# Recommender forward pass: field-aware pairwise interactions and a two-layer batch-normalised network

A Trainium2 kernel in raw Bass, and a series of changes to it. Each change is traced through the code, then its result is given.

The kernel walks 170 units, each a tile of at most 128 features for one half of the 1024 batch columns; `unit(j)` maps the first four units to tiles 0, 1, 0, 1 and halves 0, 0, 1, 1. GpSimd gathers embedding rows into three `gath` slots, the tensor engine forms dense products in `rps`, and the vector engine clips the products at zero and adds the two into `x`. The tensor engine transposes `x` into `tps`, the scalar and vector engines split that into `xhi` and `xlo`, and `layer1` accumulates three products per unit and hidden-layer half into four `acc` banks. Semaphores such as `x_done`, `t_done`, `hi_done`, `lo_done` and `mm_done` count units and order the reuse of slots. The tail normalises by batch statistics, runs the second layer and adds the factorization-machine terms.

## The inputs

The reference program's inputs, by name, type and shape:

~~~text
r_X_dense: float32 [1024, 13]
r_X_sparse: int32 [1024, 26]
L0_rec_fm1_emb: float32 [26000, 1]
L0_rec_bias: float32 [1]
L0_rec_fm1_dense_W: float32 [1, 13]
L0_rec_fm1_dense_b: float32 [1]
L0_rec_emb_tables: float32 [26, 26000, 16]
L0_rec_dense_W: float32 [10816, 13]
L0_rec_dense_b: float32 [10816]
L0_rec_W1: float32 [256, 10816]
L0_rec_b1: float32 [256]
L0_rec_g1: float32 [256]
L0_rec_beta1: float32 [256]
L0_rec_W2: float32 [128, 256]
L0_rec_b2: float32 [128]
L0_rec_g2: float32 [128]
L0_rec_beta2: float32 [128]
L0_rec_Wout: float32 [1, 128]
L0_rec_bout: float32 [1]
~~~

## The kernel

This version passes the check below.

~~~python
import concourse.bass as bass
from concourse import mybir
from contextlib import ExitStack
P = 128
B = 1024
NBT = B // P
HALF = NBT // 2
NPAIR = NBT // 2
HB = B // 2
F = 26
V = F * 1000
D_EMB = 16
ROW = F * D_EMB
TROW = ROW + 1
K1 = F * ROW
H1, H2 = 256, 128
NHT = H1 // P
NDENSE = 13
DR = NDENSE + 1
EPS = 1e-5
NKT = -(-K1 // P)
NU = 2 * NKT
PARTS = 3
SPLIT_K = PARTS * PARTS * DR
FM1_COL = K1
DW = K1 + 8
DXP = 8
D_FIRST = 8 * P
D1C = (DW - D_FIRST) // DXP
D_PIECE = D_FIRST
SQ = F // 2
SPLITS = (("d", 0, 2 * P), ("x", 0, HB), ("x", HB, B), ("d", 2 * P, D_FIRST))
REST_REM = (0, 3)
REST_PART = (1, 3)
NA, NX, NXT, NWRAW, NW = 3, 4, 4, 4, 4
KPC = 2
NCH = -(-NKT // KPC)
R_AHEAD, T_AHEAD = 4, 2
W_AHEAD = 8
TURN = 2 * KPC * NW
SPLIT_WAITS = {0: 2, 2: 3, 4: 4}
EARLY = 2
WARM_START = {0: 1, 1: 1}
H1_ACT, H1_DVE = ((0, 0), (0, 1), (1, 1)), ((1, 0),)
C_B1, C_G1, C_BETA1, C_B2, C_G2, C_BETA2, C_WOUT, C_BIAS, C_BOUT = 0, 2, 4, 6, 7, 8, 9, 10, 11
C_MASK, NPAR = 12, 16
def segments(kt):
    k, end, out = kt * P, min((kt + 1) * P, K1), []
    while k < end:
        f, c = divmod(k, ROW)
        n = min(end - k, ROW - c)
        out.append((f, c, k - kt * P, n))
        k += n
    return out
def width(kt):
    return min(P, K1 - kt * P)
def unit(j):
    return (j % 2, j // 2) if j < 4 else divmod(j, 2)
def first_unit(f):
    return 2 * (f * ROW // P)
def last_unit(f):
    return 2 * (((f + 1) * ROW - 1) // P) + 1
def fm2_pairs(v):
    out = []
    for f in range(1, F):
        a = first_unit(f)
        b = first_unit(f + 1) if f + 1 < F else NU
        if a <= v < b:
            n = b - a
            out += [(f, t) for t in range(-(-NPAIR * (v - a) // n), -(-NPAIR * (v - a + 1) // n))]
    return out
def pair_count(f, t):
    return (f - 1) * NPAIR + t + 1
def keeps_at(v):
    out = []
    if v == 3:
        out += [(0, 0), (0, 1)]
    for f, t in fm2_pairs(v - 1):
        if (t + 1) * 2 % HALF == 0:
            out.append((f, (t + 1) * 2 // HALF - 1))
    return out
def recommender(nc, table, w1t, x0, d0, d1, xs, params, w2t, parts, out):
    f32, f32r, bf16, i32 = mybir.dt.float32, mybir.dt.float32r, mybir.dt.bfloat16, mybir.dt.int32
    ALU = mybir.AluOpType
    ACT = mybir.ActivationFunctionType
    AX = mybir.AxisListType
    ctx = ExitStack()
    with ctx:
        def sb(name, shape, dt):
            return ctx.enter_context(nc.sbuf_tensor(name, shape, dt))
        def pb(name, shape, dt):
            return ctx.enter_context(nc.psum_tensor(name, shape, dt))
        def sem(name):
            return ctx.enter_context(nc.semaphore(name))
        gath = sb("gath", [P, NA, NBT, TROW], f32)
        kept = sb("kept", [P, NBT, SQ, SQ, D_EMB], f32)
        x = sb("x", [P, NX, HALF, P], f32)
        xhi = sb("xhi", [P, NXT, HB], f32r)
        xlo = sb("xlo", [P, NXT, HB], f32r)
        wraw = sb("wraw", [P, NWRAW, KPC * H1], f32)
        whi = sb("whi", [P, NW, KPC * H1], f32r)
        wlo = sb("wlo", [P, NW, KPC * H1], f32r)
        dense = sb("dense", [P, DW], bf16)
        xd = sb("xd", [P, B], bf16)
        prod = sb("prod", [P, 2, 2, (F - 1) * D_EMB], f32)
        fm2 = sb("fm2", [P, NBT, F - 1], f32)
        fm1 = sb("fm1", [P, F, NBT], f32)
        idx = sb("idx", [P, F, NBT], i32)
        par = sb("par", [P, NPAR], f32)
        w2 = sb("w2", [P, NHT, H2], f32)
        ident = sb("ident", [P, P], f32)
        stats = sb("stats", [P, NHT + 1, 2, 6], f32)
        mv = sb("mv", [P, NHT + 1, 2], f32)
        bn = sb("bn", [P, 9, NHT + 1], f32)
        fin = sb("fin", [P, 6, NBT], f32)
        warm = sb("warm", [P, 3], f32)
        kept_flat = kept[:].rearrange("p a b c d -> p (a b c d)")
        def room(at, n):
            return kept_flat[:, at:at + n]
        raw = {"x": room(0, B), "d": room(1024, D_FIRST)}
        rem = {"x": room(2048, B), "d": room(3072, D_FIRST)}
        head = {"x": room(4096, B // 2).bitcast(bf16), "d": room(4608, D_FIRST // 2).bitcast(bf16)}
        mid = {"x": room(5120, B // 2).bitcast(bf16), "d": room(5632, D_FIRST // 2).bitcast(bf16)}
        part = dense[:, D_FIRST:D_FIRST + PARTS * D1C].rearrange("p (j c) -> p j c", j=PARTS)
        left_at = D_FIRST + (PARTS + 1) * D1C // 2 * 2
        left = dense[:, left_at:left_at + 2 * D1C].bitcast(f32)
        xi = room(14336, F * NBT).bitcast(i32)
        of = room(14592, F * NBT).bitcast(i32)
        xf = room(14848, F * NBT)
        neg = room(15104, F * NBT)
        h1 = room(0, NHT * B).rearrange("p (t b) -> p t b", t=NHT)
        h2 = room(2048, B)
        acc = [[pb(f"acc{t}{g}", [P, HB], f32) for g in range(2)] for t in range(NHT)]
        rps = [pb(f"rps{i}", [P, HALF, P], f32) for i in range(2)]
        tps = [pb(f"tps{i}", [P, HB], f32) for i in range(2)]
        x0_in, d0_in, d1_in, xs_in, par_in, par2_in = (
            sem(n) for n in ("x0_in", "d0_in", "d1_in", "xs_in", "par_in", "par2_in"))
        idx_ready, offs_ready, part_ready, rest_ready, parts_out = (
            sem(n) for n in ("idx_ready", "offs_ready", "part_ready", "rest_ready", "parts_out"))
        head_done, rem_done, mid_done, split_done = (
            sem(n) for n in ("head_done", "rem_done", "mid_done", "split_done"))
        dense_in = sem("dense_in")
        w_in = [sem(f"w_in{i}") for i in range(NWRAW)]
        gathered = [[sem(f"gathered{i}_{g}") for g in range(2)] for i in range(NA)]
        ident0, ident_ready = sem("ident0"), sem("ident_ready")
        r_done, x_done, t_done, hi_done, lo_done, mm_done = (
            sem(n) for n in ("r_done", "x_done", "t_done", "hi_done", "lo_done", "mm_done"))
        whi_done, wlo_done = sem("whi_done"), sem("wlo_done")
        prod_done, acc_done, keep_done, fm1_done = sem("prod_done"), sem("acc_done"), sem("keep_done"), sem("fm1_done")
        last_done = sem("last_done")
        step_done, warm_ready, std_done, l2_done, h2_done, logit_done = (
            sem(n) for n in ("step_done", "warm_ready", "std_done", "l2_done", "h2_done", "logit_done"))
        h1_done = [[sem(f"h1_done{t}{g}") for g in range(2)] for t in range(NHT)]
        var_done, norm_done, sum_done, y_done, y_out = (
            sem(n) for n in ("var_done", "norm_done", "sum_done", "y_done", "y_out"))
        block = ctx.enter_context(nc.Block())
        def keep_count(f):
            return 2 * (f + 1)
        @block.sync
        def _(sp):
            sp.dma_start(xi, xs).then_inc(xs_in, 16)
            sp.dma_start(raw["x"][0:SPLIT_K, :], x0).then_inc(x0_in, 16)
            for c in range(NWRAW):
                if 1 <= c <= 2:
                    sp.wait_ge(gathered[0][c - 1], 16 * HALF)
                sp.dma_start(wraw[:, c, :], w1t[c]).then_inc(w_in[c], 16)
            sp.dma_start(w2[:], w2t).then_inc(par2_in, 16)
            def load_w(c):
                sp.wait_ge(wlo_done, c - NWRAW + 1)
                sp.dma_start(wraw[:, c % NWRAW, :], w1t[c]).then_inc(w_in[c % NWRAW], 16)
            load_w(NWRAW)
            sp.wait_ge(part_ready, PARTS)
            sp.dma_start(parts.rearrange("j r g c -> (r g) j c"), part[0:DR * DXP, :, :]).then_inc(parts_out, 16)
            sp.wait_ge(parts_out, 16)
            rows = parts.rearrange("j r g c -> (j r) (g c)")
            def load_dense(at, n):
                for i in range(PARTS):
                    to = slice(i * PARTS * DR, (i + 1) * PARTS * DR)
                    if isinstance(at, int):
                        dst, src = dense[to, at:at + n], rows[:, at - D_FIRST:at - D_FIRST + n]
                    else:
                        dst, src = dense[to, bass.ds(at, n)], rows[:, bass.ds(at - D_FIRST, n)]
                    sp.dma_start(dst, src).then_inc(dense_in, 16)
            load_dense(D_FIRST, D_PIECE)
            first = NWRAW + 3
            for c in range(NWRAW + 1, first):
                load_w(c)
            turns = (NCH - first) // NWRAW - 1
            with nc.sync.Fori(0, turns) as turn:
                base = turn * NWRAW
                for j in range(first, first + NWRAW):
                    sp.wait_ge(wlo_done, base + (j - NWRAW + 1))
                    sp.dma_start(wraw[:, j % NWRAW, :], w1t[bass.ds(base + j, 1)].rearrange("c p h -> p (c h)")).then_inc(
                        w_in[j % NWRAW], 16)
                sp.wait_ge(dense_in, turn * (16 * PARTS) + 16 * PARTS)
                load_dense(turn * D_PIECE + (D_FIRST + D_PIECE), D_PIECE)
            for c in range(first + turns * NWRAW, NCH):
                load_w(c)
            sp.wait_ge(dense_in, (turns + 1) * 16 * PARTS)
            at = D_FIRST + (turns + 1) * D_PIECE
            load_dense(at, DW - at)
            sp.wait_ge(y_done, 1)
            sp.dma_start(out, fin[:, 5, :]).then_inc(y_out, 16)
            sp.wait_ge(y_out, 16)
        @block.gpsimd
        def _(pool):
            nc.gpsimd.iota(of, pattern=[[V // F, F], [0, NBT]], base=0, channel_multiplier=0).then_inc(offs_ready, 1)
            nc.gpsimd.memset(ident[:], 0.0).then_inc(ident0, 1)
            pool.wait_ge(ident0, 1)
            nc.gpsimd.affine_select(out=ident[:], in_=ident[:], compare_op=ALU.not_equal, fill=1.0, base=0,
                                    pattern=[[-1, P]], channel_multiplier=1).then_inc(ident_ready, 1)
            chunk = 0
            pool.wait_ge(idx_ready, 1)
            for f in range(F + NA):
                if f == 1:
                    pool.wait_ge(idx_ready, 2)
                while chunk < NCH and (f >= F or KPC * 2 * chunk <= f * 2 * ROW // P - 5):
                    if chunk >= NW:
                        pool.wait_ge(mm_done, 2 * KPC * (chunk - NW + 1))
                    pool.wait_ge(whi_done, chunk + 1)
                    nc.gpsimd.tensor_tensor(wlo[:, chunk % NW, :], wraw[:, chunk % NWRAW, :],
                                            whi[:, chunk % NW, :].bitcast(f32), ALU.subtract).then_inc(wlo_done, 1)
                    chunk += 1
                if f >= NA:
                    old = f - NA
                    pool.wait_ge(x_done, last_unit(old) + 1)
                    pool.wait_ge(keep_done, keep_count(old))
                    nc.gpsimd.tensor_copy(fm1[:, old, :], gath[:, old % NA, :, ROW]).then_inc(fm1_done, 1)
                if f < F:
                    if f >= NA:
                        pool.wait_ge(fm1_done, f - NA + 1)
                    for t in range(NBT):
                        nc.gpsimd.indirect_dma_start(
                            gath[:, f % NA, t, :], None, table,
                            bass.IndirectOffsetOnAxis(ap=idx[:, f, t:t + 1], axis=0)).then_inc(gathered[f % NA][t // HALF], 16)
        @block.scalar
        def _(act):
            def make_whi(c):
                act.wait_ge(w_in[c % NWRAW], 16 * (c // NWRAW + 1))
                if c >= NW:
                    act.wait_ge(mm_done, 2 * KPC * (c - NW + 1))
                nc.scalar.copy(whi[:, c % NW, :], wraw[:, c % NWRAW, :]).then_inc(whi_done, 1)
            def accumulate(f, t):
                act.wait_ge(prod_done, pair_count(f, t))
                for i in range(2):
                    row = prod[:, pair_count(f, t) % 2, i, 0:f * D_EMB]
                    last = nc.scalar.activation(row, row, ACT.Copy, accum_out=fm2[:, 2 * t + i, f - 1:f])
                last.then_inc(acc_done, 1)
            def keep(f, g):
                tiles = slice(g * HALF, (g + 1) * HALF)
                src = gath[:, f % NA, tiles, 0:ROW].rearrange("p b (t d) -> p b t d", d=D_EMB)
                if f >= 1:
                    act.wait_ge(prod_done, pair_count(f, (g + 1) * HALF // 2 - 1))
                if f == 0:
                    act.wait_ge(gathered[0][g], 16 * HALF)
                    act.wait_ge(split_done, len(SPLITS))
                    act.wait_ge(idx_ready, 2)
                if f < SQ:
                    last = nc.scalar.copy(kept[:, tiles, f, :, :], src[:, :, SQ:F, :])
                    if f + 1 < SQ:
                        last = nc.scalar.copy(kept[:, tiles, f + 1:SQ, f, :], src[:, :, f + 1:SQ, :])
                elif f + 1 < F:
                    c = f - SQ
                    last = nc.scalar.copy(kept[:, tiles, c + 1:SQ, c, :], src[:, :, f + 1:F, :])
                else:
                    last = act.nop()
                last.then_inc(keep_done, 1)
            act.dma_start(par[:], params).then_inc(par_in, 16)
            act.dma_start(raw["d"][0:SPLIT_K, :], d0).then_inc(d0_in, 16)
            act.wait_ge(warm_ready, 1)
            nc.scalar.activation(warm[:, 1:2], warm[:, 0:1], ACT.Sqrt)
            def split_head(n):
                of_, a, b = SPLITS[n]
                act.wait_ge(x0_in if of_ == "x" else d0_in, 16)
                nc.scalar.copy(head[of_][0:SPLIT_K, a:b], raw[of_][0:SPLIT_K, a:b]).then_inc(head_done, 1)
            def split_mid(n):
                of_, a, b = SPLITS[n]
                act.wait_ge(rem_done, n + 1)
                nc.scalar.copy(mid[of_][0:SPLIT_K, a:b], rem[of_][0:SPLIT_K, a:b]).then_inc(mid_done, 1)
            def rest_part(j):
                if j == 0:
                    act.wait_ge(d1_in, 16)
                else:
                    act.wait_ge(rest_ready, j)
                nc.scalar.copy(part[0:DR * DXP, j, :], left[0:DR * DXP, :]).then_inc(part_ready, 1)
            split_head(0)
            split_head(1)
            split_mid(0)
            act.dma_start(left[0:DR * DXP, :], d1).then_inc(d1_in, 16)
            split_head(2)
            split_mid(1)
            split_mid(2)
            split_head(3)
            make_whi(0)
            rest_part(0)
            chunk = 1
            for s in range(-R_AHEAD, NU):
                u = s + T_AHEAD
                if 0 <= u < NU:
                    w = width(unit(u)[0])
                    act.wait_ge(t_done, u + 1)
                    if u >= NXT:
                        act.wait_ge(mm_done, u - NXT + 1)
                    nc.scalar.copy(xhi[0:w, u % NXT, :], tps[u % 2][0:w, :]).then_inc(hi_done, 1)
                if u == 0:
                    split_mid(3)
                while chunk < NCH and max(1 - T_AHEAD, 2 * KPC * chunk - W_AHEAD) <= s:
                    make_whi(chunk)
                    chunk += 1
                if s in REST_PART:
                    rest_part(1 + REST_PART.index(s))
                for f, g in keeps_at(s + R_AHEAD):
                    keep(f, g)
                for f, t in fm2_pairs(s + R_AHEAD - 1):
                    accumulate(f, t)
            act.wait_ge(var_done, 1)
            nc.scalar.activation(bn[:, 1, 0:NHT], bn[:, 0, 0:NHT], ACT.Sqrt).then_inc(std_done, 1)
            act.wait_ge(norm_done, 1)
            act.wait_ge(prod_done, pair_count(F - 1, NPAIR - 1))
            for t, g in H1_ACT:
                nc.scalar.activation(h1[:, t, g * HB:(g + 1) * HB], acc[t][g][:], ACT.Relu, bias=bn[:, 6, t:t + 1],
                                     scale=bn[:, 5, t:t + 1]).then_inc(h1_done[t][g], 1)
            act.wait_ge(var_done, 2)
            nc.scalar.activation(bn[:, 1, NHT:NHT + 1], bn[:, 0, NHT:NHT + 1], ACT.Sqrt).then_inc(std_done, 1)
            nc.scalar.activation(warm[:, 2:3], warm[:, 0:1], ACT.Sigmoid)
            act.wait_ge(norm_done, 2)
            for g in range(2):
                nc.scalar.activation(h2[:, g * HB:(g + 1) * HB], rps[g][:].rearrange("p a b -> p (a b)"), ACT.Relu,
                                     bias=bn[:, 6, NHT:NHT + 1], scale=bn[:, 5, NHT:NHT + 1]).then_inc(h2_done, 1)
            act.wait_ge(sum_done, 1)
            nc.scalar.activation(fin[:, 5, :], fin[:, 4, :], ACT.Sigmoid).then_inc(y_done, 1)
        @block.vector
        def _(dve):
            steps = [0]
            def link(ins):
                steps[0] += 1
                ins.then_inc(step_done, 1)
                dve.wait_ge(step_done, steps[0])
            nc.vector.memset(warm[:, 0:1], 1.0).then_inc(warm_ready, 1)
            def split_rem(n):
                of_, a, b = SPLITS[n]
                m = C_MASK + (0 if of_ == "x" else 2)
                dve.wait_ge(head_done, n + 1)
                nc.vector.scalar_tensor_tensor(
                    out=rem[of_][0:SPLIT_K, a:b], in0=head[of_][0:SPLIT_K, a:b], scalar=par[0:SPLIT_K, m:m + 1],
                    in1=raw[of_][0:SPLIT_K, a:b], op0=ALU.mult, op1=ALU.add).then_inc(rem_done, 1)
            def split_last(n):
                of_, a, b = SPLITS[n]
                m = C_MASK + (1 if of_ == "x" else 3)
                dve.wait_ge(mid_done, n + 1)
                nc.vector.scalar_tensor_tensor(
                    out={"x": xd, "d": dense}[of_][0:SPLIT_K, a:b], in0=mid[of_][0:SPLIT_K, a:b],
                    scalar=par[0:SPLIT_K, m:m + 1], in1=rem[of_][0:SPLIT_K, a:b], op0=ALU.mult,
                    op1=ALU.add).then_inc(split_done, 1)
            def rest_rem(j):
                dve.wait_ge(part_ready, j + 1)
                rows = left[0:DR * DXP, :]
                nc.vector.tensor_tensor(rows, rows, part[0:DR * DXP, j, :], ALU.subtract).then_inc(rest_ready, 1)
            dve.wait_ge(xs_in, 16)
            dve.wait_ge(offs_ready, 1)
            for a, b in ((0, NBT), (NBT, F * NBT)):
                link(nc.vector.tensor_tensor(xf[:, a:b], xi[:, a:b], of[:, a:b], ALU.add))
                link(nc.vector.tensor_scalar(neg[:, a:b], xf[:, a:b], 0.0, float(V), ALU.is_lt, ALU.mult))
                link(nc.vector.tensor_tensor(xf[:, a:b], xf[:, a:b], neg[:, a:b], ALU.add))
                nc.vector.tensor_scalar(idx[:].rearrange("p f t -> p (f t)")[:, a:b], xf[:, a:b], 0.0, float(V - 1),
                                        ALU.max, ALU.min).then_inc(idx_ready, 1)
            dve.wait_ge(par_in, 16)
            split_rem(0)
            split_rem(1)
            split_last(0)
            split_rem(2)
            split_last(1)
            split_last(2)
            def multiply(f, t):
                tiles = slice(2 * t, 2 * t + 2)
                a = gath[:, f % NA, tiles, 0:ROW].rearrange("p b (t d) -> p b t d", d=D_EMB)
                dve.wait_ge(keep_done, keep_count(f - 1) - 1 + 2 * t // HALF)
                n = pair_count(f, t)
                if n > 2:
                    dve.wait_ge(acc_done, n - 2)
                o = prod[:, n % 2, :, 0:f * D_EMB].rearrange("p b (t d) -> p b t d", d=D_EMB)
                if f < SQ:
                    last = nc.vector.tensor_tensor(o, a[:, :, 0:f, :], kept[:, tiles, f, 0:f, :], ALU.mult)
                else:
                    c = f - SQ
                    last = nc.vector.tensor_tensor(o[:, :, 0:SQ, :], a[:, :, 0:SQ, :], kept[:, tiles, 0:SQ, c, :],
                                                   ALU.mult)
                    if c:
                        last = nc.vector.tensor_tensor(o[:, :, SQ:f, :], a[:, :, SQ:f, :],
                                                       kept[:, tiles, c, 0:c, :], ALU.mult)
                last.then_inc(prod_done, 1)
            def make_x(u):
                kt, g = unit(u)
                dve.wait_ge(r_done, u + 1)
                if u >= NX:
                    dve.wait_ge(t_done, u - NX + 1)
                for f, c, o, n in segments(kt):
                    dve.wait_ge(gathered[f % NA][g], 16 * HALF * (f // NA + 1))
                    last = nc.vector.scalar_tensor_tensor(
                        out=x[:, u % NX, :, o:o + n], in0=rps[u % 2][:, :, o:o + n], scalar=0.0,
                        in1=gath[:, f % NA, g * HALF:(g + 1) * HALF, c:c + n], op0=ALU.max, op1=ALU.add)
                last.then_inc(x_done, 1)
            def make_lo(u):
                w = width(unit(u)[0])
                dve.wait_ge(hi_done, u + 1)
                nc.vector.tensor_tensor(xlo[0:w, u % NXT, :], tps[u % 2][0:w, :],
                                        xhi[0:w, u % NXT, :].bitcast(f32), ALU.subtract).then_inc(lo_done, 1)
            make_x(0)
            make_x(1)
            split_rem(3)
            make_lo(0)
            split_last(3)
            make_lo(1)
            for s in range(EARLY - R_AHEAD, NU):
                if s in REST_REM:
                    rest_rem(REST_REM.index(s))
                u = s + R_AHEAD
                if u < NU:
                    make_x(u)
                    for f, t in fm2_pairs(u):
                        multiply(f, t)
                if EARLY <= s + T_AHEAD < NU:
                    make_lo(s + T_AHEAD)
            def normalise(first, n, bias, g, beta):
                c = slice(first, first + n)
                raw_mean, var = mv[:, c, 0], mv[:, c, 1]
                nc.vector.tensor_scalar_add(bn[:, 0, c], var, EPS).then_inc(var_done, 1)
                link(nc.vector.tensor_tensor(bn[:, 8, c], raw_mean, par[:, bias:bias + n], ALU.add))
                nc.vector.tensor_tensor(bn[:, 7, c], par[:, bias:bias + n], bn[:, 8, c], ALU.subtract)
                nc.vector.tensor_scalar_mul(bn[:, 4, c], bn[:, 0, c], -0.5)
                dve.wait_ge(std_done, 1 if first == 0 else 2)
                link(nc.vector.reciprocal(bn[:, 2, c], bn[:, 1, c]))
                nc.vector.tensor_tensor(bn[:, 1, c], bn[:, 2, c], par[:, g:g + n], ALU.mult)
                for t in range(first, first + n):
                    last = nc.vector.scalar_tensor_tensor(out=bn[:, 3, t:t + 1], in0=bn[:, 4, t:t + 1],
                                                          scalar=bn[:, 2, t:t + 1], in1=bn[:, 2, t:t + 1],
                                                          op0=ALU.mult, op1=ALU.mult)
                link(last)
                link(nc.vector.scalar_tensor_tensor(out=bn[:, 5, c], in0=bn[:, 3, c], scalar=1.5, in1=bn[:, 1, c],
                                                    op0=ALU.add, op1=ALU.mult))
                for t in range(first, first + n):
                    last = nc.vector.scalar_tensor_tensor(
                        out=bn[:, 6, t:t + 1], in0=bn[:, 7, t:t + 1], scalar=bn[:, 5, t:t + 1],
                        in1=par[:, beta + t - first:beta + t - first + 1], op0=ALU.mult, op1=ALU.add)
                link(last)
                dve.sem_inc(norm_done, 1)
            for g in range(2):
                for t in range(NHT):
                    if g == 0:
                        dve.wait_ge(mm_done, NU - 1)
                    else:
                        dve.wait_ge(last_done, t + 1)
                    last = nc.vector.bn_stats(stats[:, t, g, :], acc[t][g][:])
            link(last)
            for t in range(NHT):
                last = nc.vector.bn_aggr(mv[:, t, :], stats[:, t, :, :])
            link(last)
            normalise(0, NHT, C_B1, C_G1, C_BETA1)
            for t, g in H1_DVE:
                o = h1[:, t, g * HB:(g + 1) * HB]
                link(nc.vector.tensor_scalar(o, acc[t][g][:], bn[:, 5, t:t + 1], bn[:, 6, t:t + 1], ALU.mult, ALU.add))
                nc.vector.tensor_scalar_max(o, o, 0.0).then_inc(h1_done[t][g], 1)
            dve.wait_ge(fm1_done, F)
            dve.wait_ge(acc_done, pair_count(F - 1, NPAIR - 1))
            nc.vector.tensor_reduce(fin[:, 0, :], fm1[:].rearrange("p f t -> p t f"), AX.X, ALU.add)
            link(nc.vector.tensor_reduce(fin[:, 1, :], fm2[:], AX.X, ALU.add))
            link(nc.vector.tensor_tensor(fin[:, 2, :], fin[:, 0, :], fin[:, 1, :], ALU.add))
            link(nc.vector.tensor_scalar(fin[:, 3, :], fin[:, 2, :], par[:, C_BIAS:C_BIAS + 1],
                                         par[:, C_BOUT:C_BOUT + 1], ALU.add, ALU.add))
            for g in range(2):
                dve.wait_ge(l2_done, g + 1)
                last = nc.vector.bn_stats(stats[:, NHT, g, :], rps[g][:].rearrange("p a b -> p (a b)"))
            link(last)
            link(nc.vector.bn_aggr(mv[:, NHT, :], stats[:, NHT, :, :]))
            normalise(NHT, 1, C_B2, C_G2, C_BETA2)
            dve.wait_ge(logit_done, 1)
            nc.vector.tensor_tensor(fin[:, 4, :], tps[0][:, 0:NBT], fin[:, 3, :], ALU.add).then_inc(sum_done, 1)
        @block.tensor
        def _(pe):
            def stay_warm(n):
                for _ in range(n):
                    nc.tensor.matmul(tps[1][:], xd[0:SPLIT_K, 0:P], xd[0:SPLIT_K, 0:HB], start=True, stop=True)
            def dense_products(base, j):
                kt, g = unit(j)
                w = width(kt)
                if j in SPLIT_WAITS:
                    pe.wait_ge(split_done, SPLIT_WAITS[j])
                if kt >= D_FIRST // P and j % (2 * D_PIECE // P) == 0:
                    pe.wait_ge(dense_in, base * (16 * PARTS // TURN) + 16 * PARTS * (kt // (D_PIECE // P)))
                if j >= 2:
                    pe.wait_ge(x_done, base + (j - 1))
                cols = slice(kt * P, kt * P + w) if isinstance(base, int) else bass.ds(base * (P // 2) + kt * P, P)
                for q in range(HALF):
                    t = g * HALF + q
                    last = nc.tensor.matmul(rps[j % 2][:, q, 0:w], xd[0:SPLIT_K, t * P:(t + 1) * P],
                                            dense[0:SPLIT_K, cols], start=True, stop=True)
                last.then_inc(r_done, 1)
            def transposes(base, j):
                w = width(unit(j)[0])
                pe.wait_ge(x_done, base + (j + 1))
                if j >= 2:
                    pe.wait_ge(lo_done, base + (j - 1))
                for q in range(HALF):
                    last = nc.tensor.transpose(tps[j % 2][0:w, q * P:(q + 1) * P], x[:, j % NX, q, 0:w], ident[:])
                last.then_inc(t_done, 1)
            def layer1(base, j):
                kt, g = unit(j)
                w = width(kt)
                c = kt // KPC
                if j % (2 * KPC) == 0:
                    pe.wait_ge(wlo_done, (base if isinstance(base, int) else base // (2 * KPC)) + (c + 1))
                pe.wait_ge(lo_done, base + (j + 1))
                for t in range(NHT):
                    col = kt % KPC * H1 + t * P
                    hi, lo = whi[0:w, c % NW, col:col + P], wlo[0:w, c % NW, col:col + P]
                    nc.tensor.matmul(acc[t][g][:], hi, xhi[0:w, j % NXT, :], start=(kt == 0), stop=False)
                    nc.tensor.matmul(acc[t][g][:], hi, xlo[0:w, j % NXT, :], start=False, stop=False)
                    last = nc.tensor.matmul(acc[t][g][:], lo, xhi[0:w, j % NXT, :], start=False,
                                            stop=(kt == NKT - 1))
                    if j == NU - 1:
                        last.then_inc(last_done, 1)
                if j < NU - 1:
                    last.then_inc(mm_done, 1)
            def step(base, j):
                if j + R_AHEAD < NU:
                    dense_products(base, j + R_AHEAD)
                if 0 <= j + T_AHEAD < NU:
                    transposes(base, j + T_AHEAD)
                if j >= EARLY:
                    layer1(base, j)
            pe.wait_ge(ident_ready, 1)
            for j in range(-R_AHEAD, TURN):
                if j == 0:
                    for i in range(EARLY):
                        layer1(0, i)
                step(0, j)
                if j + R_AHEAD in WARM_START:
                    stay_warm(WARM_START[j + R_AHEAD])
            turns = (NU - R_AHEAD) // TURN - 1
            with nc.tensor.Fori(0, turns) as turn:
                for j in range(TURN, 2 * TURN):
                    step(turn * TURN, j)
            for j in range((turns + 1) * TURN, NU):
                step(0, j)
            stay_warm(18)
            pe.wait_ge(par_in, 16)
            pe.wait_ge(par2_in, 16)
            for g in range(2):
                for t in range(NHT):
                    pe.wait_ge(h1_done[t][g], 1)
                    last = nc.tensor.matmul(rps[g][:].rearrange("p a b -> p (a b)"), w2[:, t, :],
                                            h1[:, t, g * HB:(g + 1) * HB], start=(t == 0), stop=(t == NHT - 1))
                last.then_inc(l2_done, 1)
            stay_warm(14)
            for t in range(NBT):
                nc.tensor.matmul(tps[0][:, t:t + 1], xd[0:SPLIT_K, t * P:(t + 1) * P],
                                 dense[0:SPLIT_K, FM1_COL:FM1_COL + 1], start=True, stop=False)
                pe.wait_ge(h2_done, t // HALF + 1)
                last = nc.tensor.matmul(tps[0][:, t:t + 1], h2[:, t * P:(t + 1) * P], par[:, C_WOUT:C_WOUT + 1],
                                        start=False, stop=True)
            last.then_inc(logit_done, 1)
def kernel(r_X_dense, r_X_sparse, L0_rec_fm1_emb, L0_rec_bias, L0_rec_fm1_dense_W, L0_rec_fm1_dense_b,
           L0_rec_emb_tables, L0_rec_dense_W, L0_rec_dense_b, L0_rec_W1, L0_rec_b1, L0_rec_g1, L0_rec_beta1,
           L0_rec_W2, L0_rec_b2, L0_rec_g2, L0_rec_beta2, L0_rec_Wout, L0_rec_bout):
    import numpy as np
    import concourse.bacc as bacc
    from concourse.bass_utils import run_bass_kernel_spmd
    def a(v):
        return np.asarray(v)
    def by_field(v):
        v = a(v)
        return v.reshape(F, F, D_EMB, -1).transpose(1, 0, 2, 3).reshape(K1, -1)
    table = np.concatenate([a(L0_rec_emb_tables).transpose(1, 0, 2).reshape(V, ROW), a(L0_rec_fm1_emb)], axis=1)
    w1 = np.zeros((NCH * KPC * P, H1), np.float32)
    w1[:K1] = by_field(a(L0_rec_W1).T)
    w1 = w1.reshape(NCH, KPC, P, H1).transpose(0, 2, 1, 3).reshape(NCH, P, KPC * H1)
    dw = np.zeros((DR, DW), np.float32)
    dw[:NDENSE, :K1] = by_field(L0_rec_dense_W).T
    dw[NDENSE, :K1] = by_field(L0_rec_dense_b)[:, 0]
    dw[:NDENSE, FM1_COL] = a(L0_rec_fm1_dense_W)[0]
    dw[NDENSE, FM1_COL] = a(L0_rec_fm1_dense_b)[0]
    dx = np.ones((DR, B), np.float32)
    dx[:NDENSE] = a(r_X_dense).reshape(P, NBT, NDENSE).transpose(2, 1, 0).reshape(NDENSE, B)
    x0 = np.tile(dx, (PARTS * PARTS, 1))
    d0 = np.tile(dw[:, :D_FIRST], (PARTS * PARTS, 1))
    d1 = dw[:, D_FIRST:].reshape(DR * DXP, D1C)
    xs = a(r_X_sparse).reshape(P, NBT, F).transpose(0, 2, 1).reshape(P, F * NBT)
    params = np.zeros((P, NPAR), np.float32)
    params[:, C_B1:C_B1 + NHT] = a(L0_rec_b1).reshape(NHT, P).T
    params[:, C_G1:C_G1 + NHT] = a(L0_rec_g1).reshape(NHT, P).T
    params[:, C_BETA1:C_BETA1 + NHT] = a(L0_rec_beta1).reshape(NHT, P).T
    params[:, C_B2], params[:, C_G2], params[:, C_BETA2] = a(L0_rec_b2), a(L0_rec_g2), a(L0_rec_beta2)
    params[:, C_WOUT] = a(L0_rec_Wout)[0]
    params[:, C_BIAS] = a(L0_rec_bias)[0]
    params[:, C_BOUT] = a(L0_rec_bout)[0]
    row = np.arange(SPLIT_K)
    for c, p in ((C_MASK, row // (PARTS * DR)), (C_MASK + 2, row // DR % PARTS)):
        params[:SPLIT_K, c] = np.where(p >= 1, -1.0, 0.0)
        params[:SPLIT_K, c + 1] = np.where(p >= 2, -1.0, 0.0)
    w2 = a(L0_rec_W2).T.reshape(NHT, P, H2).transpose(1, 0, 2)
    nc = bacc.Bacc("TRN2", target_bir_lowering=False, num_devices=1)
    arrays, args = {}, []
    for name, v in (("table", table), ("w1t", w1), ("x0", x0), ("d0", d0), ("d1", d1), ("xs", xs), ("params", params), ("w2t", w2)):
        arrays[name] = np.ascontiguousarray(v)
        args.append(nc.dram_tensor(name, v.shape, mybir.dt.from_np(v.dtype), kind="ExternalInput").ap())
    parts = nc.dram_tensor("parts", (PARTS, DR, DXP, D1C), mybir.dt.bfloat16, kind="Internal").ap()
    out = nc.dram_tensor("y", (P, NBT), mybir.dt.float32, kind="ExternalOutput").ap()
    recommender(nc, *args, parts, out)
    r = run_bass_kernel_spmd(nc, [arrays], core_ids=[0])
    return np.asarray(r.results[0]["y"]).reshape(B, 1)
~~~

## The check

Each version is built for the chip and then run in the instruction-level simulator with its race detector on. The run must end, and the outputs must be finite and agree with the reference within bounds. A version can fail by a data race (a PSUM bank conflict among them), a semaphore race, a deadlock, NaN or inf, wrong values, a read of memory that it has not written, or a refusal by the build. The simulator fills memory that was never written with NaN and refuses most reads of bytes that still belong to an earlier tile.

## Change 1, to the kernel above

~~~diff
--- before.py
+++ after.py
@@ -526,16 +526,14 @@
                     dense_products(base, j + R_AHEAD)
                 if 0 <= j + T_AHEAD < NU:
                     transposes(base, j + T_AHEAD)
-                if j >= EARLY:
+                if j >= 0:
                     layer1(base, j)
+            def stay_warm(n):
+                for _ in range(n):
+                    nc.tensor.matmul(tps[1][:], xd[0:SPLIT_K, 0:P], xd[0:SPLIT_K, 0:HB], start=True, stop=True)
             pe.wait_ge(ident_ready, 1)
             for j in range(-R_AHEAD, TURN):
-                if j == 0:
-                    for i in range(EARLY):
-                        layer1(0, i)
                 step(0, j)
-                if j + R_AHEAD in WARM_START:
-                    stay_warm(WARM_START[j + R_AHEAD])
             turns = (NU - R_AHEAD) // TURN - 1
             with nc.tensor.Fori(0, turns) as turn:
                 for j in range(TURN, 2 * TURN):
~~~

`step` now runs `layer1` from unit 0 on instead of from `EARLY`, the separate `layer1` calls for units 0 and 1 and the `WARM_START` matmuls go, and `stay_warm` is defined a second time. Two things are to be checked: whether `dense_products` and `transposes` of `step(0, 0)` wait on nothing that needs `layer1(0, 0)`, and whether no reader of `tps[1]` relies on the removed matmuls.

`step(0, 0)` issues `dense_products(0, 4)`, which waits for `split_done` 4 and `x_done` 3, then `transposes(0, 2)`, which waits for `x_done` 3 and `lo_done` 1. These come from `split_last(3)`, `make_x(2)` and `make_lo(0)`. Behind them stand `hi_done` 1 and 2, `t_done` 1 and 2 and `r_done` 3, all fed by products and transposes issued at j = -4 to -1. `layer1` raises `mm_done`, and the first waits on that are the `xhi` copy of unit 4 and the weight slots reused by chunk 4. No part of the chain needs `layer1(0, 0)`.

The removed matmuls were issued at j = -4 and -3 and carried no increment. Unit 1 is the first whose `tps[1]` is read, and both readers come after `t_done` 2, when `transposes(0, 1)` has rewritten all 128 partitions and 512 columns.

The second `stay_warm` has the body of the first. Its two remaining calls follow `layer1` of unit 169, which waited for `lo_done` 170, so every reader of `tps[1]` has finished.

Verdict: it passes the check.

Result: the version passed the check.

## Change 2, to the kernel above

~~~diff
--- before.py
+++ after.py
@@ -111,7 +111,7 @@
         ident = sb("ident", [P, P], f32)
         stats = sb("stats", [P, NHT + 1, 2, 6], f32)
         mv = sb("mv", [P, NHT + 1, 2], f32)
-        bn = sb("bn", [P, 9, NHT + 1], f32)
+        bn = sb("bn", [P, 8, NHT + 1], f32)
         fin = sb("fin", [P, 6, NBT], f32)
         warm = sb("warm", [P, 3], f32)
         kept_flat = kept[:].rearrange("p a b c d -> p (a b c d)")
@@ -267,6 +267,7 @@
                 last.then_inc(keep_done, 1)
             act.dma_start(par[:], params).then_inc(par_in, 16)
             act.dma_start(raw["d"][0:SPLIT_K, :], d0).then_inc(d0_in, 16)
+            act.dma_start(left[0:DR * DXP, :], d1).then_inc(d1_in, 16)
             act.wait_ge(warm_ready, 1)
             nc.scalar.activation(warm[:, 1:2], warm[:, 0:1], ACT.Sqrt)
             def split_head(n):
@@ -283,21 +284,22 @@
                 else:
                     act.wait_ge(rest_ready, j)
                 nc.scalar.copy(part[0:DR * DXP, j, :], left[0:DR * DXP, :]).then_inc(part_ready, 1)
-            split_head(0)
-            split_head(1)
-            split_mid(0)
-            act.dma_start(left[0:DR * DXP, :], d1).then_inc(d1_in, 16)
-            split_head(2)
-            split_mid(1)
-            split_mid(2)
-            split_head(3)
+            for n in range(len(SPLITS) + 1):
+                if n < len(SPLITS):
+                    split_head(n)
+                if n >= 1:
+                    split_mid(n - 1)
             make_whi(0)
             rest_part(0)
-            chunk = 1
+            make_whi(1)
+            chunk = 2
             for s in range(-R_AHEAD, NU):
+                while chunk < NCH and 2 * KPC * chunk - W_AHEAD <= s:
+                    make_whi(chunk)
+                    chunk += 1
                 u = s + T_AHEAD
                 if 0 <= u < NU:
-                    w = width(unit(u)[0])
+                    w = width(u // 2)
                     act.wait_ge(t_done, u + 1)
                     if u >= NXT:
                         act.wait_ge(mm_done, u - NXT + 1)
@@ -425,24 +427,18 @@
                 c = slice(first, first + n)
                 raw_mean, var = mv[:, c, 0], mv[:, c, 1]
                 nc.vector.tensor_scalar_add(bn[:, 0, c], var, EPS).then_inc(var_done, 1)
-                link(nc.vector.tensor_tensor(bn[:, 8, c], raw_mean, par[:, bias:bias + n], ALU.add))
-                nc.vector.tensor_tensor(bn[:, 7, c], par[:, bias:bias + n], bn[:, 8, c], ALU.subtract)
-                nc.vector.tensor_scalar_mul(bn[:, 4, c], bn[:, 0, c], -0.5)
+                link(nc.vector.tensor_tensor(bn[:, 2, c], raw_mean, par[:, bias:bias + n], ALU.add))
+                link(nc.vector.tensor_tensor(bn[:, 7, c], par[:, bias:bias + n], bn[:, 2, c], ALU.subtract))
                 dve.wait_ge(std_done, 1 if first == 0 else 2)
                 link(nc.vector.reciprocal(bn[:, 2, c], bn[:, 1, c]))
                 nc.vector.tensor_tensor(bn[:, 1, c], bn[:, 2, c], par[:, g:g + n], ALU.mult)
-                for t in range(first, first + n):
-                    last = nc.vector.scalar_tensor_tensor(out=bn[:, 3, t:t + 1], in0=bn[:, 4, t:t + 1],
-                                                          scalar=bn[:, 2, t:t + 1], in1=bn[:, 2, t:t + 1],
-                                                          op0=ALU.mult, op1=ALU.mult)
-                link(last)
-                link(nc.vector.scalar_tensor_tensor(out=bn[:, 5, c], in0=bn[:, 3, c], scalar=1.5, in1=bn[:, 1, c],
+                link(nc.vector.scalar_tensor_tensor(out=bn[:, 3, c], in0=bn[:, 2, c], scalar=-0.5, in1=bn[:, 2, c],
+                                                    op0=ALU.mult, op1=ALU.mult))
+                link(nc.vector.tensor_tensor(bn[:, 4, c], bn[:, 3, c], bn[:, 0, c], ALU.mult))
+                link(nc.vector.scalar_tensor_tensor(out=bn[:, 5, c], in0=bn[:, 4, c], scalar=1.5, in1=bn[:, 1, c],
                                                     op0=ALU.add, op1=ALU.mult))
-                for t in range(first, first + n):
-                    last = nc.vector.scalar_tensor_tensor(
-                        out=bn[:, 6, t:t + 1], in0=bn[:, 7, t:t + 1], scalar=bn[:, 5, t:t + 1],
-                        in1=par[:, beta + t - first:beta + t - first + 1], op0=ALU.mult, op1=ALU.add)
-                link(last)
+                link(nc.vector.tensor_tensor(bn[:, 3, c], bn[:, 7, c], bn[:, 5, c], ALU.mult))
+                link(nc.vector.tensor_tensor(bn[:, 6, c], bn[:, 3, c], par[:, beta:beta + n], ALU.add))
                 dve.sem_inc(norm_done, 1)
             for g in range(2):
                 for t in range(NHT):
~~~

The d1 load moves earlier, the head and mid splits become one loop, `make_whi` calls move, and `normalise` reuses row 2 of a smaller `bn` with whole-slice operations. Two things are to be checked: whether every write of `mid` by `split_mid` is ordered against the `split_last` that reads it, and whether each `bn` row is complete when read and finished with when rewritten.

The new loop runs n = 0 to 4 and calls `split_mid(n - 1)`, so pieces 0 to 3 are all copied before `make_whi(0)`. The lines `if u == 0:` and `split_mid(3)` remain in the main scalar loop and run at s = -2. The copy into columns 256 to 1023 of `mid["d"]` is therefore issued twice.

The second copy waits for `rem_done` 4, which preceded the first copy, and stands behind `t_done` 1. That increment follows `dense_products(0, 2)`, whose `split_done` 3 reaches back only to `split_mid(2)`. `split_last(3)` alone waits for `mid_done` 4, and it stands behind `make_lo(0)`, which needs the `xhi` copy issued just before the second `split_mid(3)`. No semaphore puts the second write after the first. Both store the same values, yet the check counts an unordered overwrite as a race. `split_last(3)` may also read those bytes during the rewrite, but the clash of the two writes exists as soon as the second is issued.

In `normalise` each reuse of `bn` rows 2 and 3 follows a `link`, so that place holds.

Verdict: it fails with a data race.

Result: the version failed with a data race.

~~~text
RaceCondition: Single-core race (core 0)
WRITE(kept) without proper synchronization with prior op WRITE(kept) which is Activation instruction #12, but this WRITE is only synchronized with Activation instructions through #11.
Prior Instruction I-1049 : ACT TensorCopy wait:S[rem_done]>=4 out=[dt.bfloat16@kept_set+11520:[[43264, 126], [1, 768]]] in=[dt.float32@kept_set+3328:[[21632, 126], [1, 768]]]  update:S[mid_done]++1
Current Instruction I-1059 : ACT TensorCopy wait:S[rem_done]>=4 out=[dt.bfloat16@kept_set+11520:[[43264, 126], [1, 768]]] in=[dt.float32@kept_set+3328:[[21632, 126], [1, 768]]]  update:S[mid_done]++1
~~~

## Change 3, on top of change 1

~~~diff
--- before.py
+++ after.py
@@ -496,7 +496,7 @@
                                             dense[0:SPLIT_K, cols], start=True, stop=True)
                 last.then_inc(r_done, 1)
             def transposes(base, j):
-                w = width(unit(j)[0])
+                w = width(j // 2)
                 pe.wait_ge(x_done, base + (j + 1))
                 if j >= 2:
                     pe.wait_ge(lo_done, base + (j - 1))
@@ -504,7 +504,7 @@
                     last = nc.tensor.transpose(tps[j % 2][0:w, q * P:(q + 1) * P], x[:, j % NX, q, 0:w], ident[:])
                 last.then_inc(t_done, 1)
             def layer1(base, j):
-                kt, g = unit(j)
+                kt, g = divmod(j, 2)
                 w = width(kt)
                 c = kt // KPC
                 if j % (2 * KPC) == 0:
~~~

`transposes` takes its width from `j // 2`, and `layer1` takes `kt` and `g` from `divmod(j, 2)`, both in place of `unit(j)`. Two things are to be checked: whether the width in `transposes` equals that of the tile in `x` for every unit, and whether `layer1` pairs each `xhi` and `xlo` slot with the weight rows and the `acc` bank of the unit held there.

`unit(j)` gives tiles 0, 1, 0, 1 for units 0 to 3, where `j // 2` gives 0, 0, 1, 1; from unit 4 on the two agree. `width` is 128 for every tile except 84, where 10816 - 84 * 128 leaves 64, and units 168 and 169 give tile 84 either way. The width in `transposes` is therefore unchanged.

Slot 1 of `xhi` and `xlo` holds unit 1, which `make_x` built from `unit(1)` = (1, 0): features 128 to 255, columns 0 to 511. `layer1` now takes (0, 1) for it, so `col` selects the weights of features 0 to 127 and the product goes to `acc[t][1]`. Slot 2 holds (0, 1), and `layer1` takes (1, 0), so tile 1's weights meet tile 0's features of the second half in `acc[t][0]`.

Chunk `c` is 0 for all four units and `mm_done` still rises once per unit, so no wait changes and nothing blocks. Both halves of `acc` carry one tile's product from the wrong features and the wrong batch rows, and this goes through the normalisation into every output.

Verdict: it gives wrong values.

Result: the version gave wrong values.

~~~text
output 0 (1024, 1): relative error 4.925e-02 (under 2e-2 is asked for); farthest at (287, 0): 0.4207806885242462 for 0.5083127021789551
~~~

## Change 4, to the kernel above

~~~diff
--- before.py
+++ after.py
@@ -431,18 +431,13 @@
                 dve.wait_ge(std_done, 1 if first == 0 else 2)
                 link(nc.vector.reciprocal(bn[:, 2, c], bn[:, 1, c]))
                 nc.vector.tensor_tensor(bn[:, 1, c], bn[:, 2, c], par[:, g:g + n], ALU.mult)
-                for t in range(first, first + n):
-                    last = nc.vector.scalar_tensor_tensor(out=bn[:, 3, t:t + 1], in0=bn[:, 4, t:t + 1],
-                                                          scalar=bn[:, 2, t:t + 1], in1=bn[:, 2, t:t + 1],
-                                                          op0=ALU.mult, op1=ALU.mult)
-                link(last)
-                link(nc.vector.scalar_tensor_tensor(out=bn[:, 5, c], in0=bn[:, 3, c], scalar=1.5, in1=bn[:, 1, c],
+                link(nc.vector.scalar_tensor_tensor(out=bn[:, 3, c], in0=bn[:, 2, c], scalar=-0.5, in1=bn[:, 2, c],
+                                                    op0=ALU.mult, op1=ALU.mult))
+                link(nc.vector.tensor_tensor(bn[:, 4, c], bn[:, 3, c], bn[:, 0, c], ALU.mult))
+                link(nc.vector.scalar_tensor_tensor(out=bn[:, 5, c], in0=bn[:, 4, c], scalar=1.5, in1=bn[:, 1, c],
                                                     op0=ALU.add, op1=ALU.mult))
-                for t in range(first, first + n):
-                    last = nc.vector.scalar_tensor_tensor(
-                        out=bn[:, 6, t:t + 1], in0=bn[:, 7, t:t + 1], scalar=bn[:, 5, t:t + 1],
-                        in1=par[:, beta + t - first:beta + t - first + 1], op0=ALU.mult, op1=ALU.add)
-                link(last)
+                link(nc.vector.tensor_tensor(bn[:, 3, c], bn[:, 7, c], bn[:, 5, c], ALU.mult))
+                link(nc.vector.tensor_tensor(bn[:, 6, c], bn[:, 3, c], par[:, beta:beta + n], ALU.add))
                 dve.sem_inc(norm_done, 1)
             for g in range(2):
                 for t in range(NHT):
@@ -542,7 +537,7 @@
                     step(turn * TURN, j)
             for j in range((turns + 1) * TURN, NU):
                 step(0, j)
-            stay_warm(18)
+            stay_warm(15)
             pe.wait_ge(par_in, 16)
             pe.wait_ge(par2_in, 16)
             for g in range(2):
@@ -551,7 +546,7 @@
                     last = nc.tensor.matmul(rps[g][:].rearrange("p a b -> p (a b)"), w2[:, t, :],
                                             h1[:, t, g * HB:(g + 1) * HB], start=(t == 0), stop=(t == NHT - 1))
                 last.then_inc(l2_done, 1)
-            stay_warm(14)
+            stay_warm(12)
             for t in range(NBT):
                 nc.tensor.matmul(tps[0][:, t:t + 1], xd[0:SPLIT_K, t * P:(t + 1) * P],
                                  dense[0:SPLIT_K, FM1_COL:FM1_COL + 1], start=True, stop=False)
~~~

`normalise` replaces its per-column operations by whole-slice ones that use rows 3 and 4 of `bn` for intermediates, and the last two `stay_warm` counts drop. Two things are to be checked: whether the new sequence leaves the same scale in `bn` row 5 and bias in row 6, and whether every read and rewrite of rows 3, 4 and 7 follows a `link` that covers the earlier access.

Let v be row 0 and r be row 2. The removed lines made row 3 = (-0.5 v) r r and row 5 = (row 3 + 1.5) times row 1, where row 1 is r times gamma. The new ones make row 3 = -0.5 r r, row 4 = row 3 times v and row 5 = (row 4 + 1.5) times row 1. Both give gamma r (1.5 - 0.5 v r r). Row 6 is still row 7 times row 5 plus beta, in two steps over the same `par` columns.

The subtraction into row 7 and the kept `tensor_scalar_mul` into row 4 have no `link`. The linked `reciprocal` follows both in a queue that the Trainium skill (PSUM — Partial Sum Buffer) calls strict FIFO, and its wait precedes the rewrite of row 4 and the read of row 7. Row 3 is written, read into row 4 and rewritten only after the linked row 5; each of these carries its own `link`.

The 15 and 12 `stay_warm` matmuls write only `tps[1]`, which nothing reads after `lo_done` 170, and they raise no semaphore.

Verdict: it passes the check.

Result: the version passed the check.

## Change 5, to the kernel above

~~~diff
--- before.py
+++ after.py
@@ -111,7 +111,7 @@
         ident = sb("ident", [P, P], f32)
         stats = sb("stats", [P, NHT + 1, 2, 6], f32)
         mv = sb("mv", [P, NHT + 1, 2], f32)
-        bn = sb("bn", [P, 9, NHT + 1], f32)
+        bn = sb("bn", [P, 8, NHT + 1], f32)
         fin = sb("fin", [P, 6, NBT], f32)
         warm = sb("warm", [P, 3], f32)
         kept_flat = kept[:].rearrange("p a b c d -> p (a b c d)")
@@ -425,8 +425,8 @@
                 c = slice(first, first + n)
                 raw_mean, var = mv[:, c, 0], mv[:, c, 1]
                 nc.vector.tensor_scalar_add(bn[:, 0, c], var, EPS).then_inc(var_done, 1)
-                link(nc.vector.tensor_tensor(bn[:, 8, c], raw_mean, par[:, bias:bias + n], ALU.add))
-                nc.vector.tensor_tensor(bn[:, 7, c], par[:, bias:bias + n], bn[:, 8, c], ALU.subtract)
+                link(nc.vector.tensor_tensor(bn[:, 2, c], raw_mean, par[:, bias:bias + n], ALU.add))
+                nc.vector.tensor_tensor(bn[:, 7, c], par[:, bias:bias + n], bn[:, 2, c], ALU.subtract)
                 nc.vector.tensor_scalar_mul(bn[:, 4, c], bn[:, 0, c], -0.5)
                 dve.wait_ge(std_done, 1 if first == 0 else 2)
                 link(nc.vector.reciprocal(bn[:, 2, c], bn[:, 1, c]))
@@ -542,7 +542,7 @@
                     step(turn * TURN, j)
             for j in range((turns + 1) * TURN, NU):
                 step(0, j)
-            stay_warm(18)
+            stay_warm(15)
             pe.wait_ge(par_in, 16)
             pe.wait_ge(par2_in, 16)
             for g in range(2):
@@ -551,7 +551,7 @@
                     last = nc.tensor.matmul(rps[g][:].rearrange("p a b -> p (a b)"), w2[:, t, :],
                                             h1[:, t, g * HB:(g + 1) * HB], start=(t == 0), stop=(t == NHT - 1))
                 last.then_inc(l2_done, 1)
-            stay_warm(14)
+            stay_warm(12)
             for t in range(NBT):
                 nc.tensor.matmul(tps[0][:, t:t + 1], xd[0:SPLIT_K, t * P:(t + 1) * P],
                                  dense[0:SPLIT_K, FM1_COL:FM1_COL + 1], start=True, stop=False)
~~~

`bn` shrinks from nine rows to eight, `normalise` holds the shifted mean in row 2 instead of row 8, and the last two `stay_warm` counts drop. Two things are to be checked: whether the subtraction that reads `bn` row 2 is ordered before the `reciprocal` that writes it, and whether no wait or reader of `tps[1]` depends on the number of `stay_warm` matmuls.

The add that writes `bn[:, 2, c]` is inside `link`, so its result is complete before `nc.vector.tensor_tensor(bn[:, 7, c], par[:, bias:bias + n], bn[:, 2, c], ALU.subtract)` reads it. That subtraction has no `link` and no increment, and neither has the `tensor_scalar_mul` after it. The next wait is `std_done`, raised by the scalar `Sqrt`, which waited for `var_done`. `var_done` was raised by `tensor_scalar_add`, ahead of both the add and the subtraction.

`reciprocal` then writes `bn[:, 2, c]`, the row the subtraction reads. The newest vector completion waited for is that of the add, the ninth `link`: six for the indices, one for `bn_stats`, one for `bn_aggr` and this one. Nothing covers the subtraction's read. The queue order does not supply it: the Trainium skill (VectorE: DVE Perf Modes) describes the flush between ops as a start-to-start gap and no data-visibility fence.

The `stay_warm` matmuls write `tps[1]` after its last reader and carry no increment, so their number binds nothing. The write over row 2 in the first `normalise` call races with the read.

Verdict: it fails with a data race.

Result: the version failed with a data race.

~~~text
RaceCondition: Single-core race (core 0)
WRITE(bn) without proper synchronization with prior op READ(bn) which is DVE instruction #554, but this WRITE is only synchronized with DVE instructions through #553.
Prior Instruction I-3627 : DVE TensorTensor wait:S[step_done]>=9 out=[dt.float32@bn_set+21:[[24, 128], [1, 2]]] in=[dt.float32@par_set:[[16, 128], [1, 2]], dt.float32@bn_set+6:[[24, 128], [1, 2]]] op=AluOpType.subtract 
Current Instruction I-3630 : DVE Reciprocal wait:S[std_done]>=1 out=[dt.float32@bn_set+6:[[24, 128], [1, 2]]] in=[dt.float32@bn_set+3:[[24, 128], [1, 2]]]  update:S[step_done]++1
~~~

## Change 6, on top of change 4

~~~diff
--- before.py
+++ after.py
@@ -416,18 +416,30 @@
                     rest_rem(REST_REM.index(s))
                 u = s + R_AHEAD
                 if u < NU:
-                    make_x(u)
+                    kt, g = divmod(u, 2)
+                    dve.wait_ge(r_done, u + 1)
+                    if u >= NX:
+                        dve.wait_ge(t_done, u - NX + 1)
+                    for f, c, o, n in segments(kt):
+                        dve.wait_ge(gathered[f % NA][g], 16 * HALF * (f // NA + 1))
+                        last = nc.vector.scalar_tensor_tensor(
+                            out=x[:, u % NX, :, o:o + n], in0=rps[u % 2][:, :, o:o + n], scalar=0.0,
+                            in1=gath[:, f % NA, g * HALF:(g + 1) * HALF, c:c + n], op0=ALU.max, op1=ALU.add)
+                    last.then_inc(x_done, 1)
                     for f, t in fm2_pairs(u):
                         multiply(f, t)
-                if EARLY <= s + T_AHEAD < NU:
-                    make_lo(s + T_AHEAD)
+                u = s + T_AHEAD
+                if 0 <= u < NU:
+                    w = width(u // 2)
+                    dve.wait_ge(hi_done, u + 1)
+                    nc.vector.tensor_tensor(xlo[0:w, u % NXT, :], tps[u % 2][0:w, :],
+                                            xhi[0:w, u % NXT, :].bitcast(f32), ALU.subtract).then_inc(lo_done, 1)
             def normalise(first, n, bias, g, beta):
                 c = slice(first, first + n)
                 raw_mean, var = mv[:, c, 0], mv[:, c, 1]
                 nc.vector.tensor_scalar_add(bn[:, 0, c], var, EPS).then_inc(var_done, 1)
-                link(nc.vector.tensor_tensor(bn[:, 8, c], raw_mean, par[:, bias:bias + n], ALU.add))
-                nc.vector.tensor_tensor(bn[:, 7, c], par[:, bias:bias + n], bn[:, 8, c], ALU.subtract)
-                nc.vector.tensor_scalar_mul(bn[:, 4, c], bn[:, 0, c], -0.5)
+                link(nc.vector.tensor_tensor(bn[:, 2, c], raw_mean, par[:, bias:bias + n], ALU.add))
+                link(nc.vector.tensor_tensor(bn[:, 7, c], par[:, bias:bias + n], bn[:, 2, c], ALU.subtract))
                 dve.wait_ge(std_done, 1 if first == 0 else 2)
                 link(nc.vector.reciprocal(bn[:, 2, c], bn[:, 1, c]))
                 nc.vector.tensor_tensor(bn[:, 1, c], bn[:, 2, c], par[:, g:g + n], ALU.mult)
@@ -537,7 +549,7 @@
                     step(turn * TURN, j)
             for j in range((turns + 1) * TURN, NU):
                 step(0, j)
-            stay_warm(15)
+            stay_warm(18)
             pe.wait_ge(par_in, 16)
             pe.wait_ge(par2_in, 16)
             for g in range(2):
@@ -546,7 +558,7 @@
                     last = nc.tensor.matmul(rps[g][:].rearrange("p a b -> p (a b)"), w2[:, t, :],
                                             h1[:, t, g * HB:(g + 1) * HB], start=(t == 0), stop=(t == NHT - 1))
                 last.then_inc(l2_done, 1)
-            stay_warm(12)
+            stay_warm(14)
             for t in range(NBT):
                 nc.tensor.matmul(tps[0][:, t:t + 1], xd[0:SPLIT_K, t * P:(t + 1) * P],
                                  dense[0:SPLIT_K, FM1_COL:FM1_COL + 1], start=True, stop=False)
~~~

The bodies of `make_x` and `make_lo` are written out in the vector loop with units indexed by division, `normalise` uses `bn` row 2 for the shifted mean, and the `stay_warm` counts rise. Two things are to be checked: whether `kt` and `g` in the loop match what `dense_products` put in `rps` for every unit, and whether `lo_done` rises exactly once per unit.

`dense_products` fills `rps` by `unit(j)`, so unit 2 is tile 0 of half 1. The loop starts at s = -2 with u = 2, and `divmod(2, 2)` is (1, 0): it adds embedding columns 128 to 255 of half 0 to those products. This fault corrupts values, which shows only when the outputs are compared.

`make_lo(0)` and `make_lo(1)` still stand before the loop. The new condition `0 <= u < NU` admits u = 0 at s = -2 and u = 1 at s = -1, so both subtractions run again and `lo_done` rises 172 times for 170 units. The second one for unit 0 waits only for `hi_done` 1, already met, and writes slot 0 of `xlo`.

On the tensor engine `layer1(0, 0)` needs `wlo_done` 1 and `lo_done` 1; the first `make_lo(0)` supplies the latter. It reads slot 0 of `xlo` once for each t. The vector engine has by then waited for tensor work only up to `transposes(0, 1)`, through `hi_done` 2 and `t_done` 2, and `layer1(0, 0)` is issued after that. The rewrite of `xlo` races with those reads, before any output exists to compare.

Verdict: it fails with a data race.

Result: the version failed with a data race.

~~~text
RaceCondition: Single-core race (core 0)
WRITE(xlo) without proper synchronization with prior op READ(xlo) which is PE instruction #31, but this WRITE is only synchronized with PE instructions through #26.
Prior Instruction I-3730 :  PE Matmult out=[dt.float32@acc10_set:[[512, 128], [1, 512]]] in=[dt.float32r@xlo_set:[[2048, 128], [1, 512]], dt.float32r@whi_set+128:[[2048, 128], [1, 128]]] start_tensor_calc=False stop_tensor_calc=False tile_size=(128, 128) tile_position=(0, 0) 
Current Instruction I-2184 : DVE TensorTensor wait:S[hi_done]>=1 out=[dt.float32r@xlo_set:[[2048, 128], [1, 512]]] in=[dt.float32@tps0_set:[[512, 128], [1, 512]], dt.float32@xhi_set:[[2048, 128], [1, 512]]] op=AluOpType.subtract  update:S[lo_done]++1
~~~
